# A change to a kernel

A Trainium2 kernel in raw Bass. Each change is traced through the code before it is run; then its result is given, and at the end why.

## The inputs

From the reference program:

~~~python
kernel_name = 'mk_gnn_ffn_d1_gnn_r8_3fff4c'
~~~

The reference program's inputs, by name, type and shape:

~~~text
x: float32 [12500, 256]
src: int32 [212500]
dst: int32 [212500]
edge_type_8: int32 [212500]
L0_gnn_weight: float32 [8, 256, 256]
L0_gnn_sl_w: float32 [256, 256]
L0_gnn_sl_b: float32 [256]
L0_ffn_W_fx: float32 [256, 512]
L0_ffn_b_fx: float32 [512]
L0_ffn_W_x: float32 [256, 512]
L0_ffn_b_x: float32 [512]
L0_ffn_W_slice: float32 [64, 64]
L0_ffn_b_slice: float32 [64]
L0_ffn_W_q: float32 [64, 64]
L0_ffn_W_k: float32 [64, 64]
L0_ffn_W_v: float32 [64, 64]
L0_ffn_W_out: float32 [512, 256]
L0_ffn_b_out: float32 [256]
L0_ffn_temperature: float32 [1, 8, 1, 1]
~~~

## The kernel

This version passes the check below. Parts that the changes do not touch are left out, as marked.

~~~python
from contextlib import ExitStack
import numpy as np
import concourse.bass as bass
from concourse import mybir
ALU = mybir.AluOpType
ACT = mybir.ActivationFunctionType
AX_X = mybir.AxisListType.X
F32 = mybir.dt.float32
BF16 = mybir.dt.bfloat16
I32 = mybir.dt.int32
U32 = mybir.dt.uint32
ENG = mybir.EngineType
P = 128
N, D, R, E = 12500, 256, 8, 212500
DH = D // P
EPS = 1e-5
TILES = -(-N // P)
NP = TILES * P
CH = 15
# ... lines 20 to 22 left out
MG = 8
MC = MG * CH
GROUPS = -(-E // (GROUP * MG)) * MG
CHUNKS = GROUPS * CH
PREPS = GROUPS // MG
EP = GROUPS * GROUP
TPB = TILES // PREPS
LAG = 5
assert TPB * PREPS == TILES and MG % 2 == 0 and MG == TPB + 1 and MC % 2 == 0
PAD_TYPE = 64
WORK_GROUPS = -(-E // GROUP)
MG_LAST = WORK_GROUPS - (PREPS - 1) * MG
assert 1 < MG_LAST <= MG
TAIL = [(PREPS - 1, place) for place in range(MG_LAST, MG)] + [(PREPS, place) for place in range(LAG + 1)]
# ... lines 37 to 40 left out
H, C, G = 8, 64, 64
# ... lines 42 to 47 left out
def reused(turn, k, ring, per):
    if k >= ring:
        return turn * per + k - ring + 1
    return (turn - 1) * per + k + ring * ((per - 1 - k) // ring) + 1
def program(nc, x, src, dst, typ, w_rel, sl_w, sl_b, w_fx, b_fx, w_x, b_x, w_slice, b_slice,
            w_q, w_k, w_v, w_out, b_out, temp, out):
    table = nc.dram_tensor("table", (NP, D), F32, kind="Internal").ap()
    base = nc.dram_tensor("base", (NP, D), F32, kind="Internal").ap()
# ... lines 56 to 59 left out
    with ExitStack() as whole:
# ... lines 61 to 65 left out
        def sem(name):
            live.append(nc.alloc_semaphore(name=name))
            return live[-1]
# ... lines 69 to 73 left out
        ident = sb(whole, "ident", [P, P])
# ... lines 75 to 78 left out
        with ExitStack() as graph:
# ... lines 80 to 83 left out
            with ExitStack() as scope:
                prepare(nc, scope, sb, ps, sem, passed, x, src, dst, typ, w_rel, sl_w, sl_b, table, base,
                        sums, starts, ident, ones, meta, w_sb, start_row, flag)
            release()
            with ExitStack() as scope:
                main_pass(nc, scope, sb, ps, sem, passed, table, base, sums, x1, slices, w_x, b_x, w_slice,
                          b_slice, temp, ident, ones, meta, w_sb, start_row, flag, tok, tok_sum)
            release()
        with ExitStack() as scope:
            token_stage(nc, scope, sb, ps, sem, w_fx, b_fx, w_q, w_k, w_v, w_out, ident, tok, tok_sum, mix)
        with ExitStack() as scope:
            output_pass(nc, scope, sb, ps, sem, b_out, x1, slices, out, ident, mix)
def prepare(nc, scope, sb, ps, sem, passed, x, src, dst, typ, w_rel, sl_w, sl_b, table, base, sums, starts,
            ident, ones, meta, w_sb, start_row, flag):
    x_t = sb(scope, "p_x", [P, TPB, D])
    hn = sb(scope, "p_hn", [P, TPB, D])
    xb = sb(scope, "p_xb", [P, TPB, D])
    own = sb(scope, "p_own", [P, TPB, D])
    hT = sb(scope, "p_hT", [P, 2, DH, P])
    stats = sb(scope, "p_stats", [P, TPB, 6])
    mv = sb(scope, "p_mv", [P, TPB, 2])
    var = sb(scope, "p_var", [P, TPB])
    std = sb(scope, "p_std", [P, TPB])
    rstd = sb(scope, "p_rstd", [P, TPB])
    slw = sb(scope, "p_slw", [P, DH, D])
    slT = sb(scope, "p_slT", [P, DH, D])
    slb = sb(scope, "p_slb", [P, D])
    zero = sb(scope, "p_zero", [P, 2640])
    raw = sb(scope, "p_raw", [MC, 4, P], I32)
    rows = sb(scope, "p_rows", [MC, 4, P])
    key = sb(scope, "p_key", [MC, 2, P])
    junk = sb(scope, "p_junk", [MC, P])
    ow = sb(scope, "p_ow", [MC, 4])
    oi = sb(scope, "p_oi", [MC, 2], I32)
    over = sb(scope, "p_over", [MC, 4])
    bad = sb(scope, "p_bad", [MC, 4])
    bad_sum = sb(scope, "p_bad_sum", [MC, 4])
    due = sb(scope, "p_due", [MC, 1])
    bad_row = sb(scope, "p_bad_row", [MC, 1])
    first_of = sb(scope, "p_first_of", [MC, MG, CH])
    p_hT = ps(scope, "pp_hT", [P, 2, 512])
    p_own = ps(scope, "pp_own", [P, 2, 512])
    p_cols = ps(scope, "pp_cols", [P, 2, 512])
    p_small = ps(scope, "pp_small", [P, 512])
    const_ok = sem("const_ok")
    masks_ok = sem("masks_ok")
    weights_in = sem("weights_in")
    sl_turned = sem("sl_turned")
    sl_ready = sem("sl_ready")
    zero_ok = sem("zero_ok")
    due_ok = sem("due_ok")
    zero_out = sem("zero_out")
    x_in = [sem(f"x_in{k}") for k in range(TPB)]
    stats_ok = sem("stats_ok")
    mv_ok = sem("mv_ok")
    var_ok = sem("var_ok")
    std_ok = sem("std_ok")
    rstd_ok = sem("rstd_ok")
    hn_ok = sem("hn_ok")
    xb_ok = sem("xb_ok")
# ... lines 144 to 151 stand in the diff
    base_ok = sem("base_ok")
    w_ok = sem("w_ok")
    off_ok = sem("off_ok")
    key_half = sem("key_half")
    planes_ok = sem("planes_ok")
    bad_ok = sem("bad_ok")
    bad_added = sem("bad_added")
    cols_ps = sem("cols_ps")
    cols_ok = sem("cols_ok")
    starts_out = sem("starts_out")
    row_in = sem("row_in")
    bad_rowed = sem("bad_rowed")
    bad_ps = sem("bad_ps")
    flag_ok = sem("flag_ok")
    def edges(a, turn, shift=0):
        return a[bass.ds(turn * (MC * P) + shift, MC * P)].rearrange("(c p) -> c p", p=P)
    def tile(a, turn, k):
        return a[bass.ds(turn * (TPB * P) + k * P, P), :]
    with nc.Block() as block:
        @block.sync
        def _(sp):
            def load_x(turn, k):
                sp.dma_start(x_t[:, k, :], tile(x, turn, k)).then_inc(x_in[k], 16)
# ... lines 175 to 183 stand in the diff
            for h in range(DH):
                sp.dma_start(w_sb[:, h, :, :], w_rel[:, h * P:(h + 1) * P, :].rearrange("r p n -> p r n")).then_inc(weights_in, 16)
            sp.wait_ge(zero_ok, 1)
            flat = sums.rearrange("(p a) w -> p (a w)", p=P)
            for n in range(10):
                sp.dma_start(flat[:, n * 2640:(n + 1) * 2640], zero[:, :]).then_inc(zero_out, 16)
            def turn(i, first, last):
# ... lines 191 to 215 stand in the diff
            nc.gpsimd.memset(first_of[:, :, :], 0.0)
            nc.gpsimd.memset(ones[:, :], 1.0).then_inc(const_ok, 1)
            pool.wait_ge(const_ok, 1)
            nc.gpsimd.affine_select(out=ident[:, :], in_=ident[:, :], compare_op=ALU.not_equal, fill=1.0,
                                    base=0, pattern=[[-1, P]], channel_multiplier=1).then_inc(masks_ok, 1)
            nc.gpsimd.affine_select(out=first_of[:, :, :], in_=first_of[:, :, :], compare_op=ALU.not_equal, fill=1.0,
                                    base=0, pattern=[[-CH, MG], [0, CH]], channel_multiplier=1).then_inc(masks_ok, 1)
            nc.gpsimd.memset(due[:, :], float(-NP)).then_inc(due_ok, 1)
            for n in range(MG):
                for k in range(TPB):
                    turns, g = divmod(k + LAG - 2, MG)
                    if g == n:
                        pool.wait_ge(due_ok, n + 1 - (n > (LAG - 3) % MG))
                        nc.gpsimd.affine_select(out=due[:, :], in_=due[:, :], compare_op=ALU.not_equal,
                                                fill=float(P * (k + 1) - turns * TPB * P), base=-n * CH,
# ... lines 231 to 243 stand in the diff
            dve.wait_ge(due_ok, TPB + 1)
            for h in range(DH):
                dve.wait_ge(sl_turned, h + 1)
                nc.vector.tensor_copy(slT[:, h, :], p_own[:, h, 0:D]).then_inc(sl_ready, 1)
            def convert(i, first):
                dve.wait_ge(raw_in, i * 64 + 64)
                if not first:
                    dve.wait_ge(cols_ps, i)
                    dve.wait_ge(planes_ok, i * 2)
                nc.vector.tensor_copy(rows[:, :, :], raw[:, :, :]).then_inc(rows_ok, 1)
            def order(i, first):
                dve.wait_ge(rows_ok, i + 1)
                if not first:
                    dve.wait_ge(bad_added, i + 1)
                dve.sem_inc(passed, 1)
                nc.vector.tensor_tensor_reduce(junk[:, :], rows[:, 0, :], rows[:, 3, :], 1.0, 0.0, ALU.subtract,
                                               ALU.max, over[:, 0:1]).then_inc(bad_ok, 1)
            def window(i, first):
                dve.wait_ge(base_ps, i + 1)
                if not first:
                    dve.wait_ge(off_ok, i * 2)
                nc.vector.tensor_copy(ow[:, 1:2], p_small[0:MC, 0:1]).then_inc(base_ok, 1)
                dve.wait_ge(base_ok, i + 1)
                nc.vector.tensor_scalar(ow[:, 2:3], ow[:, 1:2], float(WIN - LOC), rows[:, 0, 0:1], ALU.add, ALU.min).then_inc(w_ok, 1)
            def half_key(i):
                nc.vector.scalar_tensor_tensor(out=key[:, 0, :], in0=rows[:, 1, :], scalar=float(LOC), in1=rows[:, 0, :],
                                               op0=ALU.mult, op1=ALU.add).then_inc(key_half, 1)
                nc.vector.tensor_scalar(key[:, 1, :], rows[:, 0, :], ow[:, 1:2], None, ALU.subtract).then_inc(planes_ok, 1)
            def offsets(i, first):
                dve.wait_ge(w_ok, i + 1)
                nc.vector.tensor_scalar(ow[:, 0:1], ow[:, 2:3], ow[:, 1:2], None, ALU.subtract).then_inc(off_ok, 1)
                dve.wait_ge(off_ok, i * 2 + 1)
                if not first:
                    dve.wait_ge(starts_out, i * 32)
                nc.vector.tensor_copy(oi[:, :], ow[:, 0:2]).then_inc(off_ok, 1)
            def full_key(i):
                dve.wait_ge(key_half, i + 1)
                nc.vector.tensor_scalar(key[:, 0, :], key[:, 0, :], ow[:, 2:3], None, ALU.subtract).then_inc(planes_ok, 1)
            def spans(i):
                for n, (start, width) in enumerate(((rows[:, 0, 0:1], LOC), (ow[:, 1:2], WIN))):
                    nc.vector.tensor_scalar(over[:, n + 1:n + 2], rows[:, 0, P - 1:P], float(N - 1), start,
                                            ALU.min, ALU.subtract).then_inc(bad_ok, 1)
                nc.vector.tensor_scalar(over[:, 3:4], due[:, :], ow[:, 1:2], None, ALU.subtract).then_inc(bad_ok, 1)
                dve.wait_ge(bad_ok, i * 9 + 4)
                nc.vector.tensor_scalar(due[:, :], due[:, :], float(TPB * P), None, ALU.add).then_inc(bad_ok, 1)
                for n, most in enumerate((0, LOC - 1, WIN - 1, 0)):
                    nc.vector.tensor_scalar(bad[:, n:n + 1], over[:, n:n + 1], most + 0.5, None, ALU.is_gt).then_inc(bad_ok, 1)
                dve.wait_ge(bad_ok, i * 9 + 9)
                dve.wait_ge(bad_added, i + 1)
                nc.vector.tensor_tensor(bad_sum[:, :], bad_sum[:, :], bad[:, :], ALU.add).then_inc(bad_added, 1)
            def turn(i, first, last):
                n0 = i * TPB
                convert(i, first)
                if not first:
                    dve.wait_ge(hn_ok, n0)
                for k in range(TPB):
                    dve.wait_ge(x_in[k], i * 16 + 16)
                    nc.vector.bn_stats(stats[:, k, :], x_t[:, k, :]).then_inc(stats_ok, 1)
                order(i, first)
                for k in range(TPB):
                    if k == 0:
                        dve.wait_ge(stats_ok, n0 + TPB)
                        dve.sem_inc(passed, 1)
                    nc.vector.bn_aggr(mv[:, k, :], stats[:, k, :]).then_inc(mv_ok, 1)
                dve.wait_ge(mv_ok, n0 + TPB)
                nc.vector.tensor_scalar(var[:, :], mv[:, :, 1], EPS, None, ALU.add).then_inc(var_ok, 1)
                window(i, first)
                dve.wait_ge(base_ok, i + 1)
                half_key(i)
                offsets(i, first)
                full_key(i)
                dve.wait_ge(std_ok, i + 1)
                nc.vector.reciprocal(rstd[:, :], std[:, :]).then_inc(rstd_ok, 1)
# ... lines 317 to 331 stand in the diff
            dve.wait_ge(bad_ps, 1)
# ... lines 333 to 353 stand in the diff
            pe.wait_ge(masks_ok, 2)
            pe.wait_ge(weights_in, 16 * (2 * DH + 1))
            for h in range(DH):
                for g in range(DH):
                    last = nc.tensor.transpose(p_own[:, h, g * P:(g + 1) * P], slw[:, g, h * P:(h + 1) * P], ident[:, :])
                last.then_inc(sl_turned, 1)
            pe.wait_ge(sl_ready, DH)
            def own_product(i, k, first):
# ... lines 362 to 377 stand in the diff
                    if not (first and k < 2):
                        pe.wait_ge(hT_ok, reused(i, k, 2, TPB))
                    for h in range(DH):
                        t = nc.tensor.transpose(p_hT[:, k % 2, h * P:(h + 1) * P], hn[:, k, h * P:(h + 1) * P], ident[:, :])
# ... lines 382 to 394 stand in the diff
def main_pass(nc, scope, sb, ps, sem, passed, table, base, sums, x1, slices, w_x, b_x, w_slice, b_slice, temp,
              ident, ones, meta, w_sb, start_row, flag, tok, tok_sum):
    STEPS = 2 * CH + 3
    SR, CR = 5, 2
    rows = sb(scope, "a_rows", [P, 2, CH, D])
    idx = sb(scope, "a_idx", [P, 2, CH], U32)
    kd = sb(scope, "a_kd", [P, 2, 2, CH])
    spot = sb(scope, "a_spot", [P, SR, P])
    hits = sb(scope, "a_hits", [P, 2, P], BF16)
    acc = sb(scope, "a_acc", [P, 2, DH * R, WIN])
    res = sb(scope, "a_res", [P, 2, MW])
    count = sb(scope, "a_count", [P, P])
    zeros = sb(scope, "a_zeros", [P, DH * R * WIN])
    ones_bf = sb(scope, "a_ones_bf", [P, 1], BF16)
    p_chunk = ps(scope, "ap_chunk", [P, CR, 512])
    p_acc = ps(scope, "ap_acc", [P, 2, 512])
    p_tok = ps(scope, "sp_tok", [P, 4, D])
    p_lg = ps(scope, "sp_lg", [P, HG])
    p_x = ps(scope, "sp_x", [P, 512])
    p_sum = p_x[:, D:D + 4]
    wx = sb(scope, "s_wx", [P, DH, HG])
    wxT = sb(scope, "s_wxT", [C, H, P])
    ws = sb(scope, "s_ws", [C, G])
    bxT = sb(scope, "s_bxT", [C, H])
    bsl = sb(scope, "s_bsl", [1, G])
    brow = sb(scope, "s_brow", [1, HG])
    bfull = sb(scope, "s_bfull", [P, HG])
    wxs = sb(scope, "s_wxs", [P, DH, HG])
    tmp = sb(scope, "s_tmp", [P, H])
    rtmp = sb(scope, "s_rtmp", [P, H])
    real = sb(scope, "s_real", [P, TILES])
    m = sb(scope, "s_m", [P, MW])
    bs = sb(scope, "s_bs", [P, D])
    deg = sb(scope, "s_deg", [P, 2])
    xs = sb(scope, "s_xs", [P, D])
    stats = sb(scope, "s_stats", [P, 6])
    mv = sb(scope, "s_mv", [P, 2])
    dev = sb(scope, "s_dev", [P, 3])
    xn = sb(scope, "s_xn", [P, TPB, D])
    xT = sb(scope, "s_xT", [P, DH, P])
    lg = sb(scope, "s_lg", [P, HG])
    least = sb(scope, "s_least", [P, H])
    ex = sb(scope, "s_ex", [P, HG])
    tot = sb(scope, "s_tot", [P, H])
    inv = sb(scope, "s_inv", [P, 2, H])
    sw = sb(scope, "s_sw", [P, HG])
    one_idx = sb(scope, "g_idx", [P, 1], U32)
    row_idx = sb(scope, "g_row_idx", [P, 1], U32)
    dt = sb(scope, "g_dt", [P, 2])
    mask = sb(scope, "g_mask", [P, R])
    diag = sb(scope, "g_diag", [P, P])
# ... lines 446 to 514 left out
    def per_head(a, rows=P):
        return a.rearrange("p (h a) -> p h a", a=1).to_broadcast((rows, H, G))
# ... lines 517 to 519 left out
    def load_tile(sp, t):
        behind(sp, xs_ok, t)
        sp.dma_start(m[:, :], sums[bass.ds(t * P, P), 0:MW]).then_inc(m_in, 16)
        sp.dma_start(bs[:, :], base[bass.ds(t * P, P), :]).then_inc(m_in, 16)
# ... lines 524 to 529 left out
    def tile_dve(dve, t, k, n, apart=1):
# ... lines 531 to 536 left out
        if n == 2:
            behind(dve, x1_out, t * 16)
            dve.wait_ge(deg_ok, t * 2 + 2)
            nc.vector.scalar_tensor_tensor(out=xs[:, :], in0=m[:, 0:D], scalar=deg[:, 1:2], in1=bs[:, :],
                                           op0=ALU.mult, op1=ALU.add).then_inc(xs_ok, 1)
# ... lines 542 to 548 left out
        if n == 5:
            dve.wait_ge(mv_ok, t + 1)
            nc.vector.tensor_scalar(dev[:, 0:1], mv[:, 1:2], EPS, None, ALU.add).then_inc(var_ok, 1)
# ... lines 552 to 558 left out
        if n == CH + 1:
            behind(dve, ex_ok, t)
            dve.wait_ge(lg_ps, t + 1)
            nc.vector.tensor_tensor(lg[:, :], p_lg[:, :], bfull[:, :], ALU.add).then_inc(lg_ok, 1)
# ... lines 563 to 576 left out
        if n == 2 * CH + 2:
            dve.wait_ge(sum_ok, t + 1)
            dve.wait_ge(tok_ps, t + 1)
            nc.vector.tensor_tensor(tok_sum[:, :], tok_sum[:, :], p_sum, ALU.add).then_inc(sum_ok, 1)
# ... lines 581 to 583 left out
    def deviation(act, t):
        act.wait_ge(var_ok, t + 1)
        behind(act, rstd_ok, t)
        nc.scalar.activation(dev[:, 1:2], dev[:, 0:1], ACT.Sqrt).then_inc(std_ok, 1)
    def copy_xT(act, t):
        act.wait_ge(xT_ps, t + 1)
        nc.scalar.activation(xT[:, :, :], p_x[:, 0:D].rearrange("p (h n) -> p h n", h=DH), ACT.Copy).then_inc(xT_ok, 1)
# ... lines 591 to 597 left out
    def tile_act_all(act, t):
        deviation(act, t)
        copy_xT(act, t)
        exponentials(act, t)
    def tile_pe(pe, t, k, n):
        if n == 11:
            behind(pe, sum_ok, t)
            pe.wait_ge(xn_ok, t + 1)
            for h in range(DH):
                e = nc.tensor.transpose(p_x[:, h * P:(h + 1) * P], xn[:, k, h * P:(h + 1) * P], ident[:, :])
# ... lines 608 to 628 left out
    def tiles_beside(i, place):
        found = []
        for back in range(3):
# ... lines 632 to 639 left out
            if isinstance(turn, int) and turn == PREPS:
# ... lines 641 to 643 left out
    def general_pool(pool):
        nc.gpsimd.iota(trash[:, :], pattern=[[0, 1]], base=TRASH, channel_multiplier=1,
# ... lines 646 to 649 left out
        nc.gpsimd.affine_select(out=below[:, :], in_=below[:, :], compare_op=ALU.is_gt, fill=0.0, base=0,
                                pattern=[[-1, P]], channel_multiplier=1).then_inc(consts, 1)
        def turn(j, first, last):
            pool.wait_ge(g_idx_ok, j + 1)
            pool.sem_inc(passed, 1)
            pool.indirect_dma_start(out=rows[:, 0, 0, :], out_offset=None, in_=table,
                                    in_offset=bass.IndirectOffsetOnAxis(ap=one_idx[:, 0:1], axis=0)).then_inc(g_rows_in, 16)
            pool.wait_ge(g_wide_ok, j + 1)
            pool.sem_inc(passed, 1)
            pool.wait_ge(g_row_idx_ok, j + 1)
            pool.sem_inc(passed, 1)
            pool.indirect_dma_start(out=sums, out_offset=bass.IndirectOffsetOnAxis(ap=row_idx[:, 0:1], axis=0),
                                    in_=wide[:, :], in_offset=None, compute_op=ALU.add).then_inc(g_scattered, 16)
            pool.wait_ge(g_scattered, j * 16 + 16)
            pool.sem_inc(passed, 1)
        several(pool, CHUNKS, turn)
    def general_act(act):
        def turn(j, first, last):
            if not first:
                act.wait_ge(g_rows_in, j * 16)
                act.sem_inc(passed, 1)
            nc.scalar.activation(one_idx[:, 0:1], meta[:, 0, bass.ds(j, 1)], ACT.Copy).then_inc(g_idx_ok, 1)
            act.wait_ge(g_turned, j + 1)
            if not first:
                act.wait_ge(g_part_ps, j * R)
            nc.scalar.activation(gT[:, :, :], p_chunk[:, 1, 0:D].rearrange("p (h n) -> p h n", h=DH), ACT.Copy).then_inc(g_gT_ok, 1)
            act.wait_ge(g_comb_ps, j + 1)
            if not first:
                act.wait_ge(g_scattered, j * 16)
            nc.scalar.activation(wide[:, 0:MW], p_lg[:, 0:MW], ACT.Copy).then_inc(g_wide_ok, 1)
        act.wait_ge(consts, 7)
        several(act, CHUNKS, turn)
        several(act, TILES, lambda t, first, last: tile_act_all(act, t))
    def general_dve(dve):
        dve.wait_ge(consts, 7)
        nc.vector.memset(msg[:, D:MW], 1.0).then_inc(g_before_ok, 1)
        def turn(j, first, last):
# ... lines 687 to 697 left out
            nc.vector.tensor_scalar(diag[:, :], ident[:, :], dt[:, 0:1], None, ALU.mult).then_inc(g_diag_ok, 1)
# ... lines 699 to 704 left out
            nc.vector.tensor_tensor_reduce(spill[:, :], same[:, :], below[:, :], 1.0, 0.0, ALU.mult, ALU.add,
# ... lines 706 to 714 left out
            nc.vector.tensor_tensor(row_idx[:, :], pick[:, 3:4], trash[:, :], ALU.add).then_inc(g_row_idx_ok, 1)
            dve.wait_ge(g_mask_ok, j + 1)
            for r in range(R):
# ... lines 718 to 724 left out
                nc.vector.scalar_tensor_tensor(out=msg[:, 0:D], in0=p_acc[:, r % 2, 0:D], scalar=mask[:, r:r + 1],
                                               in1=msg[:, 0:D], op0=ALU.mult, op1=ALU.add).then_inc(g_msg_ok, 1)
        several(dve, CHUNKS, turn)
        several(dve, TILES, lambda t, first, last: tile_dve_all(dve, t))
    def general_pe(pe):
        pe.wait_ge(consts, 7)
        def turn(j, first, last):
            pe.wait_ge(g_diag_ok, j + 1)
            if not first:
                pe.wait_ge(g_same_ok, j)
            nc.tensor.matmul(p_chunk[:, 0, 0:P], ones[:, :], diag[:, :], start=True, stop=True).then_inc(g_dst_ps, 1)
            pe.wait_ge(g_rows_in, j * 16 + 16)
            if not first:
                pe.wait_ge(g_gT_ok, j)
            for h in range(DH):
                t = nc.tensor.transpose(p_chunk[:, 1, h * P:(h + 1) * P], rows[:, 0, 0, h * P:(h + 1) * P], ident[:, :])
            t.then_inc(g_turned, 1)
            pe.wait_ge(g_gT_ok, j + 1)
            for r in range(R):
                if not first or r >= 2:
                    pe.wait_ge(g_msg_ok, j * R + r - 1)
                for h in range(DH):
                    m = nc.tensor.matmul(p_acc[:, r % 2, 0:D], gT[:, h, :], w_sb[:, h, r, :], start=(h == 0), stop=(h == DH - 1))
                m.then_inc(g_part_ps, 1)
            pe.wait_ge(g_msg_ok, j * R + R)
            if not first:
                pe.wait_ge(g_wide_ok, j)
            nc.tensor.matmul(p_lg[:, 0:MW], same[:, :], msg[:, :], start=True, stop=True).then_inc(g_comb_ps, 1)
        several(pe, CHUNKS, turn)
        several(pe, TILES, lambda t, first, last: tile_pe_all(pe, t))
    def general_sp(sp):
        sp.wait_ge(g_scattered, CHUNKS * 16)
        load_tile(sp, 0)
        def turn(t, first, last):
            store_x1(sp, t)
            if not last:
                load_tile(sp, t + 1)
            store_slices(sp, t)
        several(sp, TILES, turn)
    with nc.Block() as block:
        @block.sync
        def _(sp):
# ... lines 767 to 774 left out
            with sp.If(general == 0):
# ... lines 776 to 790 left out
                def turn(i, first, last):
                    for place in range(MG_LAST if last else MG):
                        beside(i, place)
                several(sp, PREPS, turn)
# ... lines 795 to 801 left out
        def _(pool):
            nc.gpsimd.iota(count[:, :], pattern=[[1, P]], base=0, channel_multiplier=0,
# ... lines 804 to 808 left out
            nc.gpsimd.affine_select(out=real[:, :], in_=real[:, :], compare_op=ALU.is_gt, fill=0.0, base=N,
                                    pattern=[[-P, TILES]], channel_multiplier=-1).then_inc(real_ok, 1)
            general = pool.value_load(flag[0:1, 0:1], min_val=0, max_val=1)
            with pool.If(general == 0):
                def accumulate(g, b):
# ... lines 814 to 816 left out
                    pool.dma_start(sums[bass.ds(start, WIN), 0:MW], res[:, b, :], accum_op=ALU.add).then_inc(accumulated, 16)
                def turn(i, first, last):
                    for place in range(MG_LAST if last else MG):
                        b = place % 2
                        g = i * MG + place
                        pool.wait_ge(idx_ok, g + 1)
                        pool.sem_inc(passed, 1)
                        for c in range(CH):
                            if not (first and place < 2):
                                pool.wait_ge(summed, (g - 2) * CH + c + 1)
                                pool.sem_inc(passed, 1)
                                if c == 5:
                                    accumulate(g - 2, b)
                                if c == CH - 1:
                                    pool.wait_ge(accumulated, (g - 1) * 16)
                                    pool.sem_inc(passed, 1)
                            pool.indirect_dma_start(
                                out=rows[:, b, c, :], out_offset=None, in_=table,
                                in_offset=bass.IndirectOffsetOnAxis(ap=idx[:, b, c:c + 1], axis=0),
                            ).then_inc(gathered[b][c], 16)
                several(pool, PREPS, turn)
# ... lines 838 to 843 left out
        def _(act):
            act.wait_ge(consts, 3)
            general = act.value_load(flag[0:1, 0:1], min_val=0, max_val=1)
            with act.If(general == 0):
                def lists(g, b):
                    nc.scalar.activation(idx[:, b, :], meta[:, 0, bass.ds(g * CH, CH)], ACT.Copy).then_inc(idx_ok, 1)
                    nc.scalar.activation(kd[:, b, :, :], meta[:, 1:3, bass.ds(g * CH, CH)], ACT.Copy).then_inc(kd_ok, 1)
                def clear(g, b):
                    nc.scalar.activation(acc[:, b, :, :].rearrange("p a n -> p (a n)"), zeros[:, :], ACT.Copy).then_inc(acc_zero, 1)
                def collect(g, b, early):
# ... lines 854 to 856 left out
                    nc.scalar.activation(res[:, b, 0:D], p_acc[:, b, 0:D], ACT.Copy)
                    nc.scalar.activation(res[:, b, D:MW], p_acc[:, b, D:MW], ACT.Copy).then_inc(res_ok, 1)
# ... lines 859 to 861 left out
                def beside(i, place, first):
# ... lines 863 to 874 left out
                    for t, k, step in work:
                        if step == 0:
                            deviation(act, t)
# ... lines 878 to 885 left out
                def turn(i, first, last):
                    for place in range(MG_LAST if last else MG):
                        beside(i, place, first)
                several(act, PREPS, turn)
# ... lines 890 to 894 left out
        def _(dve):
# ... lines 896 to 916 left out
            with dve.If(general == 0):
                def build(g, b, c, fresh, new):
# ... lines 919 to 928 left out
                    else:
                        dve.wait_ge(counted, q)
                        nc.vector.scalar_tensor_tensor(out=hits[:, b, :], in0=count[:, :], scalar=kd[:, b, 1, c:c + 1], in1=hits[:, b, :],
                                                       op0=ALU.is_equal, op1=ALU.add).then_inc(counted, 1)
                def add(g, b, c, slot, at, early):
# ... lines 934 to 940 left out
                    nc.vector.tensor_tensor(a, a, p_chunk[:, slot, 0:D].rearrange("p (a l) -> p a l", l=LOC), ALU.add).then_inc(added, 1)
                build(0, 0, 0, True, True)
                build(0, 0, 1, True, True)
                def turn(i, first, last):
                    for place in range(MG_LAST if last else MG):
                        g = i * MG + place
                        b = place % 2
                        early = first and place == 0
                        work = tiles_beside(i, place)
                        _, at = nc.values_load_multi_w_load_instructions(
                            start_row[0:1, 0, bass.ds(g * CH, CH)], engines=(ENG.DVE,), min_val=0, max_val=WIN - LOC,
                            skip_runtime_bounds_check_because="the offsets are clamped, and the flag is clear")
                        for n in range(CH):
                            c = (n + 2) % CH
                            if n < CH - 2:
                                build(g, b, c, early and c < SR, first and place < 2)
                            elif not (last and place == MG_LAST - 1):
                                build(g + 1, 1 - b, c, False, first and place == 0)
                            for t, k, step in work:
                                tile_dve(dve, t, k, step + n)
                            add(g, b, n, (place * CH + n) % CR, at[n], early)
                several(dve, PREPS, turn)
# ... lines 963 to 973 left out
        def _(pe):
            pe.wait_ge(w_in, 16 * (DH + H + 3))
            for h in range(DH):
                if h:
                    pe.wait_ge(wx_ok, 2 * h)
                for n in range(H):
                    e = nc.tensor.transpose(p_tok[0:C, n // 2, (n % 2) * P:(n % 2 + 1) * P], wx[:, h, n * C:(n + 1) * C], ident[:, :])
# ... lines 981 to 994 left out
            with pe.If(general == 0):
# ... lines 996 to 1009 left out
                def turn(i, first, last):
                    for place in range(MG_LAST if last else MG):
                        g = i * MG + place
                        b = place % 2
                        early = first and place < 2
                        work = tiles_beside(i, place)
                        for c in range(CH):
                            q = g * CH + c
                            pe.wait_ge(built, q + 1)
                            pe.wait_ge(gathered[b][c], (i * MG + place - b) * 8 + 16)
                            if not (early and b == 0 and c < CR):
                                pe.wait_ge(added, q - CR + 1)
                            for h in range(DH):
                                m = nc.tensor.matmul(p_chunk[:, (place * CH + c) % CR, h * P:(h + 1) * P], rows[:, b, c, h * P:(h + 1) * P],
                                                     spot[:, c % SR, :], start=True, stop=True)
                            m.then_inc(summed, 1)
                            if FIRST <= c < FIRST + SPAN and not (early and b == 0):
                                messages(g - 1, 1 - b, c, first and place <= 2)
                            for t, k, step in work:
                                tile_pe(pe, t, k, step + c)
                several(pe, PREPS, turn)
# ... lines 1031 to 1038 left out
def token_stage(nc, scope, sb, ps, sem, w_fx, b_fx, w_q, w_k, w_v, w_out, ident, tok, tok_sum, mix):
# ... lines 1040 to 1063 left out
    with nc.Block() as block:
        @block.sync
        def _(sp):
# ... lines 1067 to 1069 left out
            for n, w in enumerate((w_q, w_k, w_v)):
# ... lines 1071 to 1073 left out
        def _(dve):
            nc.vector.tensor_scalar(den[:, 0, :], tok_sum[:, :], 1e-5, None, ALU.add).then_inc(el, 1)
# ... lines 1076 to 1113 left out
        def _(pe):
            pe.wait_ge(el, 3)
            for j in range(4):
                for h in range(DH):
                    nc.tensor.transpose(p_a[:, h, j * P:(j + 1) * P], tn[:, j, h * P:(h + 1) * P], ident[:, :])
                m = nc.tensor.matmul(p_b[0:1, j * P:(j + 1) * P], tn[:, j, D:D + 1], ident[:, :], start=True, stop=True)
# ... lines 1120 to 1122 left out
            for n in range(H):
                own = slice(n * C, (n + 1) * C)
                for h in range(DH):
                    nc.tensor.matmul(p_c[0:C, own], wfx[:, h, own], tT[:, h, own], start=(h == 0), stop=False)
                m = nc.tensor.matmul(p_c[0:C, own], bfx[:, own], nrow[:, own], start=False, stop=True)
# ... lines 1128 to 1133 left out
            for n in range(H):
                own = slice(n * C, (n + 1) * C)
                m = nc.tensor.matmul(p_c[0:G, own], qkv[:, 0, own], qkv[:, 1, own], start=True, stop=True)
# ... lines 1137 to 1141 left out
            for n in range(H):
                m = nc.tensor.transpose(p_a[0:G, 0, n * G:(n + 1) * G], sc[:, n, :], ident[0:G, 0:G])
# ... lines 1144 to 1149 left out
def output_pass(nc, scope, sb, ps, sem, b_out, x1, slices, out, ident, mix):
    U = 7
# ... lines 1152 to 1155 left out
    xb = sb(scope, "o_xb", [P, U, D])
# ... lines 1157 to 1162 left out
    xb_ok = sem("o_xb_ok")
# ... lines 1164 to 1168 left out
    with nc.Block() as block:
        @block.sync
        def _(sp):
# ... lines 1172 to 1175 left out
            def turn(i, first, last):
                for k in range(U):
                    t = i * U + k
                    if not last:
                        sp.wait_ge(turned, t + 1)
                        sp.dma_start(sl[:, k, :], slices[bass.ds((t + U) * P, P), :]).then_inc(sl_in[k], 16)
                        sp.wait_ge(xb_ok, t + 1)
                        sp.dma_start(xt[:, k, :], x1[bass.ds((t + U) * P, P), :]).then_inc(xt_in[k], 16)
                    sp.wait_ge(ot_ok, t + 1)
                    sp.dma_start(out[bass.ds(t * P, P), :], ot[:, k, :]).then_inc(out_out[k], 16)
# ... lines 1186 to 1189 left out
        def _(pool):
            pool.wait_ge(bo_in, 16)
            def turn(i, first, last):
                for k in range(U):
                    t = i * U + k
                    if not first:
                        pool.wait_ge(ot_ok, t - U + 1)
                    pool.wait_ge(xt_in[k], i * 16 + 16)
                    nc.gpsimd.tensor_tensor(xb[:, k, :], xt[:, k, :], bo[:, :], ALU.add).then_inc(xb_ok, 1)
            several(pool, TILES // U, turn)
        @block.tensor
        def _(pe):
            def turn_slices(i, k, first):
                t = i * U + k
                pe.wait_ge(sl_in[k], i * 16 + 16)
                if not (first and k < 3):
                    pe.wait_ge(sT_ok, reused(i, k, 3, U))
                for j in range(4):
                    m = nc.tensor.transpose(p_T[:, k % 3, j * P:(j + 1) * P], sl[:, k, j * P:(j + 1) * P], ident[:, :])
                m.then_inc(turned, 1)
            def blend(i, k, first):
                t = i * U + k
                pe.wait_ge(sT_ok, t + 1)
                if not (first and k < 3):
                    pe.wait_ge(ot_ok, reused(i, k, 3, U))
# ... lines 1215 to 1217 left out
            def turn(i, first, last):
                for k in range(U):
                    turn_slices(i, k, first)
                    if k:
                        blend(i, k - 1, first)
                blend(i, U - 1, first)
            several(pe, TILES // U, turn)
        @block.scalar
        def _(act):
            def turn(i, first, last):
                for k in range(U):
                    t = i * U + k
                    act.wait_ge(turned, t + 1)
                    if not first:
                        act.wait_ge(o_ps, t - U + 1)
                    nc.scalar.activation(sT[:, k, :, :], p_T[:, k % 3, :].rearrange("p (j n) -> p j n", j=4), ACT.Copy).then_inc(sT_ok, 1)
            several(act, TILES // U, turn)
        @block.vector
        def _(dve):
            def turn(i, first, last):
                for k in range(U):
                    t = i * U + k
                    if not first:
                        dve.wait_ge(out_out[k], i * 16)
                    dve.wait_ge(o_ps, t + 1)
                    dve.wait_ge(xb_ok, t + 1)
                    nc.vector.tensor_tensor(ot[:, k, :], p_o[:, k % 3, 0:D], xb[:, k, :], ALU.add).then_inc(ot_ok, 1)
            several(dve, TILES // U, turn)
def kernel(x, src, dst, edge_type_8, L0_gnn_weight, L0_gnn_sl_w, L0_gnn_sl_b, L0_ffn_W_fx, L0_ffn_b_fx,
# ... lines 1247 to 1250 left out
    def filled(a, rows, value):
        a = np.ascontiguousarray(a)
        full = np.full((rows,) + a.shape[1:], value, a.dtype)
# ... lines 1254 to 1275 left out
~~~

## The check

Each version is built for the chip and then run in the instruction-level simulator with its race detector on. The run must end, and the outputs must be finite and agree with the reference within bounds. A version can fail by a data race, a semaphore race, a deadlock, NaN or inf, wrong values, a read of memory that it has not written, or a refusal by the build. The simulator fills memory that was never written with NaN and refuses most reads of bytes that still belong to an earlier tile.

## Change 1, to the kernel above

~~~diff
--- before.py
+++ after.py
@@ -144,8 +144,10 @@
     hT_ps = sem("hT_ps")
     hT_ok = sem("hT_ok")
     own_ps = sem("own_ps")
+    own_copied = sem("own_copied")
     own_ok = sem("own_ok")
-    stored = [sem(f"stored{k}") for k in range(TPB)]
+    table_out = [sem(f"table_out{k}") for k in range(TPB)]
+    base_out = [sem(f"base_out{k}") for k in range(TPB)]
     raw_in = sem("raw_in")
     rows_ok = sem("rows_ok")
     base_ps = sem("base_ps")
@@ -175,9 +177,13 @@
             def load_edges(turn):
                 for n, (a, shift) in enumerate(((dst, 0), (typ, 0), (src, 0), (dst, 1))):
                     sp.dma_start(raw[:, n, :], edges(a, turn, shift)).then_inc(raw_in, 16)
-            load_edges(0)
+            def store_base(turn, k):
+                sp.wait_ge(own_ok, turn * TPB + k + 1)
+                sp.dma_start(tile(base, turn, k), own[:, k, :]).then_inc(base_out[k], 16)
             for k in range(TPB):
                 load_x(0, k)
+                if k == 1:
+                    load_edges(0)
             for h in range(DH):
                 sp.dma_start(slw[:, h, :], sl_w[h * P:(h + 1) * P, :]).then_inc(weights_in, 16)
             sp.dma_start(slb[:, :], sl_b.rearrange("(a n) -> a n", a=1).to_broadcast((P, D))).then_inc(weights_in, 16)
@@ -191,25 +197,27 @@
                 sp.wait_ge(rows_ok, i + 1)
                 if not last:
                     load_edges(i + 1)
-                for k in range(TPB):
-                    sp.wait_ge(hn_ok, i * TPB + k + 1)
-                    sp.dma_start(tile(table, i, k), hn[:, k, :]).then_inc(stored[k], 16)
-                    if not last:
-                        sp.wait_ge(xb_ok, i * TPB + k + 1)
-                        load_x(i + 1, k)
                 sp.wait_ge(off_ok, i * 2 + 2)
                 for n in range(2):
                     sp.dma_start(starts[n, bass.ds(i * MC, MC)].rearrange("(c a) -> c a", a=1), oi[:, n:n + 1]).then_inc(starts_out, 16)
                 for k in range(TPB):
-                    sp.wait_ge(own_ok, i * TPB + k + 1)
-                    sp.dma_start(tile(base, i, k), own[:, k, :]).then_inc(stored[k], 16)
+                    sp.wait_ge(hn_ok, i * TPB + k + 1)
+                    sp.dma_start(tile(table, i, k), hn[:, k, :]).then_inc(table_out[k], 16)
+                    if not first:
+                        store_base(i - 1, k)
+                    if not last:
+                        sp.wait_ge(xb_ok, i * TPB + k + 1)
+                        load_x(i + 1, k)
             several(sp, PREPS, turn)
+            for k in range(TPB):
+                store_base(PREPS - 1, k)
             sp.wait_ge(starts_out, 32 * PREPS)
             sp.dma_start(start_row[0:1, :, :], starts.rearrange("(o a) c -> o a c", o=1)).then_inc(row_in, 16)
             sp.wait_ge(row_in, 16)
             sp.wait_ge(zero_out, 160)
             for k in range(TPB):
-                sp.wait_ge(stored[k], 32 * PREPS)
+                sp.wait_ge(table_out[k], 16 * PREPS)
+                sp.wait_ge(base_out[k], 16 * PREPS)
         @block.gpsimd
         def _(pool):
             nc.gpsimd.memset(ident[:, :], 0.0)
@@ -231,13 +239,20 @@
                                                 pattern=[[0, 1]], channel_multiplier=1).then_inc(due_ok, 1)
             nc.gpsimd.memset(zero[:, :], 0.0).then_inc(zero_ok, 1)
             pool.wait_ge(weights_in, 16 * (2 * DH + 1))
+            def add_x(i, k):
+                pool.wait_ge(own_copied, i * TPB + k + 1)
+                pool.wait_ge(xb_ok, i * TPB + k + 1)
+                nc.gpsimd.tensor_tensor(own[:, k, :], own[:, k, :], xb[:, k, :], ALU.add).then_inc(own_ok, 1)
             def turn(i, first, last):
                 for k in range(TPB):
+                    if not first:
+                        add_x(i - 1, k)
+                        pool.wait_ge(own_ok, (i - 1) * TPB + k + 1)
                     pool.wait_ge(x_in[k], i * 16 + 16)
-                    if not first:
-                        pool.wait_ge(own_ok, (i - 1) * TPB + k + 1)
                     nc.gpsimd.tensor_tensor(xb[:, k, :], x_t[:, k, :], slb[:, :], ALU.add).then_inc(xb_ok, 1)
             several(pool, PREPS, turn)
+            for k in range(TPB):
+                add_x(PREPS - 1, k)
         @block.vector
         def _(dve):
             nc.vector.memset(bad_sum[:, :], 0.0).then_inc(bad_added, 1)
@@ -317,15 +332,11 @@
                 dve.wait_ge(rstd_ok, i + 1)
                 for k in range(TPB):
                     if not first:
-                        dve.wait_ge(stored[k], i * 32)
+                        dve.wait_ge(table_out[k], i * 16)
                         dve.wait_ge(hT_ps, (i - 1) * TPB + k + 1)
                     nc.vector.tensor_scalar(hn[:, k, :], x_t[:, k, :], mv[:, k, 0:1], rstd[:, k:k + 1],
                                             ALU.subtract, ALU.mult).then_inc(hn_ok, 1)
                 spans(i)
-                for k in range(TPB):
-                    dve.wait_ge(own_ps, n0 + k + 1)
-                    dve.wait_ge(xb_ok, n0 + k + 1)
-                    nc.vector.tensor_tensor(own[:, k, :], p_own[:, k % 2, 0:D], xb[:, k, :], ALU.add).then_inc(own_ok, 1)
             several(dve, PREPS, turn)
             dve.wait_ge(bad_added, PREPS + 1)
             nc.vector.reduce_sum(bad_row[:, :], bad_sum[:, :], AX_X).then_inc(bad_rowed, 1)
@@ -333,21 +344,32 @@
             nc.vector.tensor_scalar(flag[:, :], p_small[0:1, 0:1], 0.5, None, ALU.is_gt).then_inc(flag_ok, 1)
         @block.scalar
         def _(act):
-            def turn(i, first, last):
+            def deviation(i, first):
                 act.wait_ge(var_ok, i + 1)
                 if not first:
                     act.wait_ge(rstd_ok, i)
                 nc.scalar.activation(std[:, :], var[:, :], ACT.Sqrt).then_inc(std_ok, 1)
-                for k in range(TPB):
-                    n = i * TPB + k
-                    act.wait_ge(hT_ps, n + 1)
-                    if not (first and k < 2):
-                        act.wait_ge(own_ps, reused(i, k, 2, TPB))
-                    nc.scalar.activation(hT[:, k % 2, :, :], p_hT[:, k % 2, 0:D].rearrange("p (h n) -> p h n", h=DH), ACT.Copy).then_inc(hT_ok, 1)
+            def copy_own(i, k, first):
+                act.wait_ge(own_ps, i * TPB + k + 1)
+                if not first:
+                    act.wait_ge(base_out[k], i * 16)
+                nc.scalar.activation(own[:, k, :], p_own[:, k % 2, 0:D], ACT.Copy).then_inc(own_copied, 1)
+            deviation(0, True)
+            def turn(i, first, last):
                 act.wait_ge(cols_ps, i + 1)
                 act.sem_inc(passed, 1)
                 nc.scalar.activation(meta[:, 0:4, bass.ds(i * MC, MC)], p_cols[:, 0, :].rearrange("p (a c) -> p a c", a=4)[:, :, 0:MC], ACT.Copy)
                 nc.scalar.activation(meta[:, 4, bass.ds(i * MC, MC)], p_cols[:, 1, 0:MC], ACT.Copy).then_inc(cols_ok, 1)
+                for k in range(TPB):
+                    act.wait_ge(hT_ps, i * TPB + k + 1)
+                    if not (first and k < 2):
+                        act.wait_ge(own_ps, reused(i, k, 2, TPB))
+                    nc.scalar.activation(hT[:, k % 2, :, :], p_hT[:, k % 2, 0:D].rearrange("p (h n) -> p h n", h=DH), ACT.Copy).then_inc(hT_ok, 1)
+                    if k:
+                        copy_own(i, k - 1, first)
+                    if k == 5 and not last:
+                        deviation(i + 1, False)
+                copy_own(i, TPB - 1, first)
             several(act, PREPS, turn)
         @block.tensor
         def _(pe):
@@ -362,16 +384,24 @@
                 n = i * TPB + k
                 pe.wait_ge(hT_ok, n + 1)
                 if not (first and k < 2):
-                    pe.wait_ge(own_ok, reused(i, k, 2, TPB))
+                    pe.wait_ge(own_copied, reused(i, k, 2, TPB))
                 for h in range(DH):
                     last = nc.tensor.matmul(p_own[:, k % 2, 0:D], hT[:, k % 2, h, :], slT[:, h, :], start=(h == 0), stop=(h == DH - 1))
                 last.then_inc(own_ps, 1)
-            def turn(i, first, last):
+            def group_starts(i, first):
                 pe.wait_ge(rows_ok, i + 1)
                 if not first:
                     pe.wait_ge(base_ok, i)
                 nc.tensor.matmul(p_small[0:MC, 0:1], first_of[:, :, :].rearrange("p g c -> p (g c)"), rows[:, 0, 0:1],
                                  start=True, stop=True).then_inc(base_ps, 1)
+            group_starts(0, True)
+            def turn(i, first, last):
+                pe.wait_ge(planes_ok, i * 2 + 2)
+                if not first:
+                    pe.wait_ge(cols_ok, i)
+                for n, plane in enumerate((rows[:, 2, :], key[:, 0, :], key[:, 1, :], rows[:, 0, :], rows[:, 1, :])):
+                    t = nc.tensor.transpose(p_cols[:, n // 4, (n % 4) * P:(n % 4) * P + MC], plane, ident[0:MC, 0:MC])
+                t.then_inc(cols_ps, 1)
                 for k in range(TPB):
                     n = i * TPB + k
                     pe.wait_ge(hn_ok, n + 1)
@@ -382,13 +412,9 @@
                     t.then_inc(hT_ps, 1)
                     if k:
                         own_product(i, k - 1, first)
+                    if k == 3 and not last:
+                        group_starts(i + 1, False)
                 own_product(i, TPB - 1, first)
-                pe.wait_ge(planes_ok, i * 2 + 2)
-                if not first:
-                    pe.wait_ge(cols_ok, i)
-                for n, plane in enumerate((rows[:, 2, :], key[:, 0, :], key[:, 1, :], rows[:, 0, :], rows[:, 1, :])):
-                    t = nc.tensor.transpose(p_cols[:, n // 4, (n % 4) * P:(n % 4) * P + MC], plane, ident[0:MC, 0:MC])
-                t.then_inc(cols_ps, 1)
             several(pe, PREPS, turn)
             pe.wait_ge(bad_rowed, 1)
             nc.tensor.matmul(p_small[0:1, 0:1], bad_row[:, :], ones[0:MC, 0:1], start=True, stop=True).then_inc(bad_ps, 1)
~~~

### Trace

1. The diff, hunk by hunk.
- Semaphores: `own_copied` is added, and `stored[k]` is split into `table_out[k]` and `base_out[k]`, a net +8.
- SP start: `load_edges(0)` moves behind two `load_x` calls, and `store_base` is defined.
- SP turn: the starts stores come first, then the table stores. The base stores run one turn late, with a tail and new final counts.
- Pool: `add_x` does `own += xb`, one turn late, with a tail.
- DVE: the hn loop waits on `table_out`, and the loop that wrote `own` is gone.
- ACT: `deviation` is hoisted one turn ahead to k == 5, `copy_own` takes `p_own` to `own`, and the meta copies move to the front.
- PE: `own_product` waits on `own_copied`, `group_starts(i+1)` moves to k == 3, and the `p_cols` transposes move to the front of the turn.

Constants: CH = 15, MG = 8, TPB = 7, MC = 120, TILES = 98, PREPS = 14. The body of `several` is left out. Its calls show turns 0..13 with `first` and `last` flags.

2. Semaphore counts and reuse. The Trainium skill's DMA page warns that two DMAs in flight on one semaphore can meet a wait early.
- `table_out[k]`: the turn i store needs `hn_ok`. Its hn write waited on `table_out[k], i * 16`, so only one is in flight.
- `base_out[k]`: the turn i store needs `own_ok` for (i,k), hence `own_copied`, and `copy_own` waited on `base_out[k], i * 16`. Again only one is in flight.
- Totals: the table gets 14 stores per k. Base gets 13 from turns 1..13 plus one from the tail, also 14. Both final waits ask for `16 * PREPS` = 224, so the count closes.

3. Who writes and reads `own[:, k, :]`? ACT writes it after `own_ps >= 7i+k+1`. Pool adds after `own_copied >= 7i+k+1`. SP stores after `own_ok >= 7i+k+1`, and ACT overwrites it next turn only after `base_out[k] >= 16i`. In turn 1, k=0 the ACT wait is 16, met by the turn 0 store issued in SP turn 1. In turn 0 there is no previous reader. The chain is closed. The Pool operands are all SBUF fp32 and only ACT touches PSUM, so the engines are legal.

4. `xb` on Pool: `add_x(i-1,k)` reads it, then `pool.wait_ge(own_ok, (i - 1) * TPB + k + 1)` precedes the overwrite. The read in `add_x` waits on `xb_ok`. Both directions carry a completion wait, and each Q7 core keeps to its own 16 partitions.

5. `p_own` banks. `own_product` waits on `reused(i,k,2,7)`. For k=2 that is 7i+1, tile 0. For k=6 it is 7i+5, tile 4. For k=0 in a later turn it is 7(i-1)+0+2*3+1 = 7i, tile 6 of the previous turn, also bank 0. For k=1 it is 7(i-1)+6, tile 5, bank 1. Each wait names the last ACT reader of the bank. The initial weight transposes into `p_own` were read by DVE before `sl_ready`, which PE awaits. There is no bank conflict.

6. Does removing the DVE own loop leave `rows`, `over` or `ow` exposed? `spans(i)` is now followed directly by `convert(i+1)`.
- `spans` reads rows in two `tensor_scalar` ops. `bad_ok` gets 1 (order) + 2 + 1 + 1 + 4 = 9 per turn, and `dve.wait_ge(bad_ok, i * 9 + 9)` waits for all of them.
- `over` is read before that same wait.
- The `bad_sum` chain has `bad_added >= i+1` before each use.
- `mv` and `rstd` readers finish by `dve.wait_ge(hn_ok, n0)` and later waits.

The removed waits protected only `own`, `p_own` and `xb`.

7. PE readers of `rows` and `key`. The transposes of turn i wait on `planes_ok >= 2i+2`. `convert(i+1)` waits on `cols_ps >= i+1`. `group_starts(i)` was observed through `base_ps >= i+1` in `window(i)`. `group_starts(i+1)` waits on `rows_ok >= i+2`, so it reads new rows, and on `base_ok >= i+1`, so `p_small` has been drained. At the end `bad_ps` writes `p_small` after `bad_rowed`, which follows the last `base_ok`. This closes.

8. `p_cols`: PE turn i waits on `cols_ok >= i`, supplied by ACT turn i-1. Of the two meta activations only the second increments. The skill's PSUM page says the ScalarE queue is strict FIFO, and the pair itself is unchanged.

9. `std` and `var`: `deviation(i+1)` waits on `var_ok >= i+2` and `rstd_ok >= i+1`. DVE rewrites `var` in turn i+1 after its own `std_ok >= i+1` in turn i. Both hazards close.

10. Is there a cycle from the hoists? First turn: SP issues all x and edge loads without waits. PE turns the weights, then `group_starts(0)` needs `rows_ok` 1. DVE reaches `convert(0)` after `sl_turned`. ACT sits in `deviation(0)` until `var_ok` 1, which needs only x loads. DVE then gets `base_ps` and finishes `full_key`, giving `planes_ok` 2, and `std_ok` 1 frees hn. PE transposes `p_cols` and ACT goes on.

11. Middle turn, PE at k == 3, waiting for `rows_ok >= i+2`. DVE must finish turn i. Its hn loop needs `table_out` of turn i-1 and `hT_ps` of turn i-1, both past. `convert(i+1)` needs `load_edges(i+1)`, issued at the head of SP turn i, and `cols_ps >= i+1`, issued at the head of PE turn i. Neither needs a later PE instruction. Before the change DVE waited on `own_ps` of turn i here, which would have blocked. That loop is gone, so the suspicion closes.

12. Middle turn, ACT at k == 5, waiting for `var_ok >= i+2`. DVE needs `x_in[0..6]` of turn i+1. SP loads tile 6 after `hn_ok` (i,6), `own_ok` (i-1,6) and `xb_ok` (i,6). The middle one is Pool `add_x(i-1,6)`, needing `own_copied` (i-1,6), the last ACT step of turn i-1. None of these needs ACT k = 6 of turn i. ACT's earlier `copy_own(i,4)` needs PE past k == 3, which step 11 frees. It also needs `base_out[4] >= 16i`, issued in SP turn i. There is no cycle.

13. PE and ACT interleave: T0, T1, OP0, T2, OP1, T3, OP2 against hT0, hT1, own0, hT2, own1, hT3, own2. OP2 needs hT2 and own0. hT2 needs T2 and OP0. own0 needs OP0. All are earlier in the other queue. At the turn border OP6 needs hT6, which follows `deviation(i+1)`, freed by step 12. ACT turn i+1 then needs `cols_ps` i+2, for which PE needs `planes_ok` 2i+4. DVE gives that after `window(i+1)`, fed by `group_starts(i+1)` from PE k == 3 of turn i.

14. SP turn i needs `off_ok >= 2i+2`, which in DVE turn i needs `base_ps >= i+1`, supplied in PE turn i-1, and `starts_out >= 32i` from SP turn i-1. SP and Pool at (i,k): `store_base(i-1,k)` waits on Pool `add_x(i-1,k)`, whose preceding Pool work needs x of turn i, loaded in SP turn i-1. Last turn: no prefetch is issued on PE or ACT, Pool's tail adds turn 13, and SP's tail stores it. Everything drains.

15. `x_t` reuse keeps `hn_ok` and `xb_ok` before `load_x(i+1,k)`. hn reuse keeps the `table_out` and `hT_ps` waits. hT writes keep `own_ps` at `reused`. `tile(base, i - 1, k)` is reached only when `not first`, so the offset is at least 0. Arithmetic on the base value is still product plus xb in fp32. No SBUF or PSUM tensor is added, and prepare holds 7 banks.

16. Weighing: no fault was found. The riskiest new access is ACT's overwrite of `own[:, k, :]` against the delayed store, closed by `act.wait_ge(base_out[k], i * 16)`. The riskiest new wait is PE's `rows_ok` inside the k loop, closed by the removal of DVE's `own_ps` wait. The residual risk lies in the left-out `several` and in dynamic expressions with `i - 1`. The forecast is a pass.

Verdict before the run: it passes the check (chance of passing: 91 in 100).

### Result

The version passed the check.

## Why change 1 passed

A near version failed with a data race:

~~~text
RaceCondition: Single-core race (core 0)
READ(p_xb) without proper synchronization with prior op WRITE(p_xb) which is Pool instruction #20, but this READ is only synchronized with Pool instructions through #18.
Prior Instruction I-460 :  PL TensorTensor wait:S[x_in0]>=16 out=[dt.float32@p_xb_set:[[1792, 128], [1, 256]]] in=[dt.float32@p_x_set:[[1792, 128], [1, 256]], dt.float32@p_slb_set:[[256, 128], [1, 256]]] op=AluOpType.add  update:S[xb_ok]++1
[cut]
~~~

From that version to this one:

~~~diff
--- before.py
+++ after.py
@@ -242,4 +242,5 @@
             def add_x(i, k):
                 pool.wait_ge(own_copied, i * TPB + k + 1)
+                pool.wait_ge(xb_ok, i * TPB + k + 1)
                 nc.gpsimd.tensor_tensor(own[:, k, :], own[:, k, :], xb[:, k, :], ALU.add).then_inc(own_ok, 1)
             def turn(i, first, last):
@@ -251,5 +252,4 @@
                     nc.gpsimd.tensor_tensor(xb[:, k, :], x_t[:, k, :], slb[:, :], ALU.add).then_inc(xb_ok, 1)
             several(pool, PREPS, turn)
-            pool.wait_ge(xb_ok, PREPS * TPB)
             for k in range(TPB):
                 add_x(PREPS - 1, k)
~~~

The easiest place to break is `xb`. The change moves the add from DVE to Pool, and the Pool instruction that writes `xb[:, k, :]` now sits on the same engine as its reader in `add_x`. The other wait there, `own_copied`, comes from ACT. `copy_own` awaits only `own_ps` and `base_out[k]`, so for tile 0 it gives no completion of the `xb` write. The line that holds is `pool.wait_ge(xb_ok, i * TPB + k + 1)`.

The near version lacked it in `add_x` and had only a wait for `PREPS * TPB` before the tail, which covers the last turn's seven adds and none inside `turn`. Its message names I-460, a Pool add into `p_xb` with `S[x_in0]>=16`, which fits the turn 0 write of tile 0. The reader is not printed; it is likely `add_x(0, 0)` at the head of turn 1. It was synchronized with Pool only through #18, while the write is #20.

The deciding rule comes from the message: Pool program order does not count as synchronization for a read after a write. In the other direction, the `own_ok` wait before the next `xb` write keeps the overwrite behind the read. Write and read both cover 128 partitions at the same places, so each Q7 core reads what it wrote itself; harm on a chip from the missing wait is not run.

The trace in hindsight. The forecast was right. Step 4 decided it: it names the `xb_ok` wait inside `add_x` and the `own_ok` wait before the overwrite, the two orders that `xb` needs. Step 16 ranked the `own` overwrite as the riskiest access, while the near run failed at `xb`. One clause is too narrow: step 10 says that `var_ok` 1 needs only x loads, but DVE reaches it after `sl_turned` and `convert(0)`, so it also needs the weights and the edge loads; those wait on nothing from ACT, so the conclusion stands. Recounted: 9 `bad_ok` increments per turn, 14 stores per `k` giving 224, 8 more semaphores, and `reused` values 7i, 7i-1, 7i+1 and 7i+5 for k = 0, 1, 2 and 6. The pass settles the doubt of step 16 about the left-out `several` and the `i - 1` expressions, in the simulator. It also bears out the absence of a cycle in steps 10 to 14.

To carry over. When an add moves onto the Pool engine that also writes one of its inputs, check that something orders each read behind that write, as the `xb_ok` wait does here: a wait on another engine that never observed the write does not order it, and a wait before the tail covers only the tail.
